# A change to a kernel

A Trainium2 kernel in raw Bass. Each change is traced through the code before it is run; then its result is given, and at the end why.

## The inputs

From the reference program:

~~~python
kernel_name = 'mk_rec_standalone_d1_rec_r8_f9ca40'
~~~

The reference program's inputs, by name, type and shape:

~~~text
r_user_idx: int32 [512]
r_context_idx: int32 [512, 3]
L0_rec_edge_index: int32 [2, 200000]
L0_rec_user_emb: float32 [12500, 32]
L0_rec_service_emb: float32 [6250, 32]
L0_rec_W1: float32 [32, 32]
L0_rec_b1: float32 [32]
L0_rec_W2: float32 [32, 32]
L0_rec_b2: float32 [32]
L0_rec_fc_W: float32 [128, 6250]
L0_rec_fc_b: float32 [6250]
~~~

## The kernel

This version passes the check below. Parts that the changes do not touch are left out, as marked.

~~~python
import concourse.bass as bass
from concourse import mybir
from contextlib import ExitStack
F32 = mybir.dt.float32
F16 = mybir.dt.float16
BF16 = mybir.dt.bfloat16
FP8 = mybir.dt.float8e4
FP8W = mybir.dt.float8e5
I32 = mybir.dt.int32
I16 = mybir.dt.int16
U8 = mybir.dt.uint8
U16 = mybir.dt.uint16
U32 = mybir.dt.uint32
ALU = mybir.AluOpType
ACT = mybir.ActivationFunctionType
AX = mybir.AxisListType
P = 128
D = 32
D3 = 3 * D
N = 6250
NH = -(-N // P)
FULL = N // P
TAIL = N - FULL * P
NP = NH * P
E = 200000
EC = E // P
ET = E - EC * P
USED = EC + 1
JH = -(-USED // P)
T = JH * P
BATCH = 512
BB = BATCH // P
CTX = 3
USERS = 12500
BANK = 512
PLO = 7
LEVELS = 15
SUBC = 1 << (LEVELS - PLO)
NS = -(-T // SUBC)
NQ2 = -(-NS * NH // P)
FRONT = 1024
GAP = P
SPAN = SUBC * P + GAP
LAST_SPAN = (T - (NS - 1) * SUBC) * P
ALL_ROWS = (NS - 1) * SPAN + LAST_SPAN
PARTS_OF = [[s for s in range(NS) if s * NH < (q + 1) * P and (s + 1) * NH > q * P] for q in range(NQ2)]
TO_ROW = max(s * NH - q * P for q in range(NQ2) for s in PARTS_OF[q])
TO_ROW_W = TO_ROW - min(s * NH - q * P for q in range(NQ2) for s in PARTS_OF[q]) + P
MAIN = USED // P * P
SIDE = EC - MAIN
WIDE = USED + P
SHORT = 12
assert NS == 7 and T - MAIN == P and USED - MAIN <= 1 << SHORT - PLO
GUARD = 1 << 29
K_DCH, K_BLK, K_DST = 21, 15, 7
PAD_KEY = GUARD | 63 << K_DCH | 63 << K_BLK
MULT = 2
LOW, HIGH, HW = 64, 100, 25
ROWS = 128
BCOL = 195
NBATCH = USED // BCOL
BUFS = 2
BMAX = USED - (NBATCH - 1) * BCOL
UNITS = 8
WORDS = HW
GC = 4
SIZES = [1, 2, 2] + [GC] * 11
NG = len(SIZES)
NW = -(-NH // GC)
PAIR = 8
BANKS = 6
SLOTS = 3
RING = 2 * GC
WORDS_BY = 96
W1_FROM, W1_EVERY = 9, 4
EARLY_UNITS = 2 * UNITS
TILES_A_STAGE, TILES_LEAD = 24, 10
FETCH_FROM, FETCH_EVERY = -14, 2
FIRST_FETCHES = {3: 3, 4: 16, 5: 28}
LAG = 3
SPILL_PARTS = 4
RUN_UP = (8, 12, 36)
AHEAD_OF = {1: 12, 3: 6}
LOADS_A_CHUNK = 4
FC_PART = 784
UNIT = 2.0 ** -9
ONE_BITS = 0x3F800000
TWOS = 0x40404040
BIT = 5
BITS = 0x01010101 << BIT
PAIR_SCALE = 2.0 ** 14
SLOT_BYTES = NH * GC * P
OH_SIDE = 100 * P
OH_HALF = 2 * OH_SIDE
TURN_AT, MIX_AT = 8, 10
U = 8
GT = -(-USED // U) * U
TURNS_G = GT // U
def float_of_bits(bits):
    import numpy as np
    return float(np.array([bits], np.int32).view(np.float32)[0])
def sort_plan():
    plan, domain = [], "T"
    for level in range(1, LEVELS + 1):
        for bit in range(level - 1, -1, -1):
            d = "T" if bit < PLO else "J"
            if d != domain:
                plan.append(("turn", level, domain))
                domain = d
            plan.append(("stage", level, bit, bit == level - 1 and level > 1, d))
    return plan
def batch_cols(n):
    return n * BCOL, (n + 1) * BCOL if n < NBATCH - 1 else USED
def chunks_of(g):
    return SIZES[g]
def first_chunk(g):
    return sum(SIZES[1:g]) if g else sum(SIZES[1:])
def fetched_before(g):
    return sum(SIZES[:g])
def group_of(b):
    return next((g for g in range(1, NG) if b < first_chunk(g) + SIZES[g]), 0)
def ring_at(g, dd):
    n = (g % 2) * GC + GC - chunks_of(g) + dd
    return n, len([k for k in range(g % 2, g, 2) if dd >= chunks_of(g) - chunks_of(k)])
def scale_of(g):
    return 2.0 ** (86 - (first_chunk(g) >> 23 - K_DCH))
def tiles_of(g):
    return NH * chunks_of(g)
def bytes_of(g):
    return -(-tiles_of(g) // 2) * 2 * P
def pairs_of(g):
    return -(-tiles_of(g) // PAIR)
def loads_of(g):
    return LOADS_A_CHUNK * chunks_of(g)
def first_half(g):
    return tiles_of(g) // 2 // PAIR * PAIR
def picks_at(g, k):
    if g < 2:
        return range(chunks_of(g + 1)) if k == (2, 0)[g] else ()
    first = 4 if g == 2 else 2
    return range(k - first, k - first + 1) if 0 <= k - first < chunks_of(g + 1) else ()
def fetch_after(g, i):
    if g in FIRST_FETCHES:
        return FIRST_FETCHES[g] + i
    return pairs_before(g - 2) + FETCH_FROM + FETCH_EVERY * i
def relative_at(g):
    return ((4, 5), (3, 6, 10, 12), (4, 7, 10, 12))[g] if g < 3 else (5, 8, 11, 14)
def pairs_before(g):
    return sum(pairs_of(k) for k in range(g))
def gcn_kernel(nc, user_idx, context_idx, edge_index, user_emb, service_emb,
               W1, b1, W2, b2, fc_W, fc_b, out):
    table = nc.dram_tensor("context_table", (NP, D), F32).ap()
    spill = nc.dram_tensor("adjacency_spill", (NG, P, SLOT_BYTES), U8).ap()
    messages = nc.dram_tensor("message_table", (NP, D), F32).ap()
    ordered = nc.dram_tensor("ordered_keys", (ALL_ROWS, 1), F32).ap()
    flag_table = nc.dram_tensor("flag_table", (P, 4), F32).ap()
    PLAN = sort_plan()
    CHUNKS = [(c, min(BANK, T - c)) for c in range(0, T, BANK)]
    NQ = len(CHUNKS)
    NCH = [(c, min(BANK, N - c)) for c in range(0, N, BANK)]
    ZC = [(c, min(16, NH - c)) for c in range(0, NH, 16)]
    ctx = ExitStack()
    with ctx:
        def sem(name):
            return ctx.enter_context(nc.semaphore(name))
        def sb(name, shape, dt):
            return ctx.enter_context(nc.sbuf_tensor(name, shape, dt))
# ... lines 168 to 198 left out
        W1b = sb("W1b", [P, P], F32)
        W2b = sb("W2b", [CTX * D, CTX * D], F32)
        bias = sb("bias", [P, D], F32)
        bias2 = sb("bias2", [CTX * D, 1], F32)
        deg = sb("deg", [P, NH], F32)
        dis = sb("dis", [P, NH], F32)
# ... lines 205 to 220 left out
        uidx = sb("uidx", [P, BB], I32)
        cidx = sb("cidx", [P, BB, CTX], I32)
        idx_f = sb("idx_f", [P, BB * (CTX + 1)], F32)
        neg_f = sb("neg_f", [P, BB * (CTX + 1)], F32)
        ucl = sb("ucl", [P, BB], I32)
        ccl = sb("ccl", [P, BB * CTX], I32)
        feat = sb("feat", [P, BB, P], F32)
        ARENA = 181888
        arena = sb("arena", [P, ARENA], U8)
        def at(offset, size, dt):
            return arena[:, offset:offset + size].bitcast(dt)
# ... lines 232 to 242 left out
        NT = NH * GC
# ... lines 244 to 254 left out
        PART_B = NH * 3 * D * 2
# ... lines 256 to 261 left out
        TB = T * 4
# ... lines 263 to 268 left out
        FREE = KEYS0 + 2 * TB
        NEXT_B = MULT * (P - 1) * 4
        same3, tails = (at(FREE + k * NEXT_B, NEXT_B, F32)[0:JH, :].rearrange("p (k q) -> p k q", k=MULT) for k in range(2))
        assert FREE + 2 * NEXT_B <= SAME0 + SLOT_BYTES
        bit4 = at(0, 4 * TB, U32).rearrange("p (k n) -> p k n", k=4)
        o = 4 * TB
        HIGH4_B = 4 * USED * 2
        high4 = at(o, HIGH4_B, BF16).rearrange("p (j n) -> p j n", j=4)
        o += HIGH4_B
        ROWS_B, COLS_B = ROWS * BMAX, P * BMAX
        rows_at, cols_at = [o, FREE], [o + ROWS_B, FREE + ROWS_B]
        SPARE = o + ROWS_B + COLS_B
        assert SPARE + 2 * WIDE * 4 + BANK * 4 <= KEYS0 and FREE + ROWS_B + COLS_B <= X0_AT
        X_T = at(SPARE + 2 * WIDE * 4, BANK * 4, F32)
        rows32 = [at(k, ROWS_B, I32).rearrange("p (k i n) -> p i k n", k=4, n=BMAX) for k in rows_at]
        rows8 = [at(k, ROWS_B, FP8).rearrange("p (w n j) -> p w n j", n=BMAX, j=4) for k in rows_at]
        cols8 = [at(k, COLS_B, FP8).rearrange("p (c n) -> p c n", n=BMAX) for k in cols_at]
        cols_pad = [at(k + HIGH * BMAX, (P - HIGH) * BMAX, I32) for k in cols_at]
        high_i = at(cols_at[1], TB, I32)
        WB = WIDE * 4
        dst_i, src_i = (at(rows_at[0] + k * WB, WB, I32) for k in range(2))
        place_c, half_c = (at(SPARE + k * WB, WB, I32) for k in range(2))
        mid_c, one_s = (at(rows_at[1] + k * WB, WB, I32) for k in range(2))
        assert 2 * WB <= ROWS_B
        iota_wide = at(rows_at[1], TO_ROW_W * 4, F32)
        block_row = y_s[:].rearrange("p k n -> p (k n)")[:, GAP:GAP + 8 * NH]
        assert TB <= HIGH * BMAX
        def wide(k):
            return at(k * GT * 4, GT * 4, F32)
        def wide3(k):
            return wide(k).rearrange("p (h f) -> p h f", f=D)
        g_lo, g_hi, g_src = wide(0), wide(1), wide(2).bitcast(I32)
        g_int = [wide(k).bitcast(I32) for k in (3, 4)]
        g_hi_wide, g_x, g_y = wide3(5), wide3(6), wide3(7)
        g_spread = [wide3(8), wide3(9)]
        o = 10 * GT * 4
        g_oh = [at(o + k * P * 4, P * 4, F32) for k in range(2)]
        o += 2 * P * 4
        g_rows = [at(o + k * D * 4, D * 4, F32) for k in range(U)]
        o += U * D * 4
        g_stage = at(o, U * 4, I32)
        o += U * 4
        g_zero = arena[0:1, o:o + BANK * 4].bitcast(F32)
        E0 = ADJ0 + SLOTS * SLOT_BYTES
        OUT_W = [2 * BANK] * 5 + [N - 10 * BANK]
        OUT_AT = [sum(OUT_W[:k]) for k in range(len(OUT_W))]
        RES_B = max(OUT_W) * 4
        res = at(E0, 4 * RES_B, F32).rearrange("p (k n) -> p k n", k=4)
        featT = at(E0 + 4 * RES_B, BATCH * 4, F32)
        xt = at(E0 + 4 * RES_B + BATCH * 4, 4 * GC * D * 4, F32).rearrange("p (k h f) -> p k h f", k=4, f=D)
        pp = [ctx.enter_context(nc.psum_tensor(f"pp{k}", [P, 2 * BANK], F32)) for k in range(3)]
        psY = ctx.enter_context(nc.psum_tensor("psY", [P, BANK], F32))
        psX = ctx.enter_context(nc.psum_tensor("psX", [P, BANK], F32))
        ps = [pp[k // 2][:, k % 2 * BANK:(k % 2 + 1) * BANK] for k in range(4)]
        bank = lambda n: pp[n % BANKS // 2][:, n % 2 * BANK:(n % 2 + 1) * BANK]
        counts_of = lambda s: psY[:, ROWS * s:ROWS * (s + 1)] if s < BB else pp[2][:, ROWS * (s - BB):ROWS * (s - BB + 1)]
        glue_ps = pp[2][:, BANK:2 * BANK]
        tables = sem("tables")
        ident_set, floats_set, bits_set = map(sem, ("ident_set", "floats_set", "bits_set"))
        dst_in, src_in, nodes_in, weights_in, heads_in, fc_in = map(sem, ("dst_in", "src_in", "nodes_in", "weights_in", "heads_in", "fc_in"))
        edges_set, consts, chain, sorted_to, front_sorted, turned, moved = map(sem, ("edges_set", "consts", "chain", "sorted_to", "front_sorted", "turned", "moved"))
        codes_set, places_set, pads_zero, words_ready, steps_ready, batch_used = map(sem, ("codes_set", "places_set", "pads_zero", "words_ready", "steps_ready", "batch_used"))
        counted, sums_set, glue_in, glue_out, root_in, root_out, dis_ready, windows = map(sem, ("counted", "sums_set", "glue_in", "glue_out", "root_in", "root_out", "dis_ready", "windows"))
        rest_ready, part_out, clamped, users_in = map(sem, ("rest_ready", "part_out", "clamped", "users_in"))
        gap_set, gap_out = map(sem, ("gap_set", "gap_out"))
        ends_turned = sem("ends_turned")
        ordered_out = [sem(f"ordered_out{k}") for k in range(NQ2)]
        follow_in, flags_set, flags_sum, bad_set = map(sem, ("follow_in", "flags_set", "flags_sum", "bad_set"))
        gat = [sem(f"gat{k}") for k in range(RING)]
        low_set = sem("low_set")
        clipped, masked, picked, fields, made1, hot_ready = map(sem, ("clipped", "masked", "picked", "fields", "made1", "hot_ready"))
        filled, evicted, y_done, y_set, x_set, x_done = map(sem, ("filled", "evicted", "y_done", "y_set", "x_set", "x_done"))
        blocks_zero, w1_turned, w1_copied, w1_done, w1_set = map(sem, ("blocks_zero", "w1_turned", "w1_copied", "w1_done", "w1_set"))
        spilled = [sem(f"spilled{k}") for k in range(SLOTS)]
        loaded = [sem(f"loaded{k}") for k in range(5)]
        y2_done, y2_read, table_ready = map(sem, ("y2_done", "y2_read", "table_ready"))
        table_out = [sem(f"table_out{k}") for k in range(4)]
        rows_in = [sem(f"rows_in{b}") for b in range(BB)]
        feat_T, feat_copied, feat_mixed, feat_ready, fc_mm, fc_read = map(sem, ("feat_T", "feat_copied", "feat_mixed", "feat_ready", "fc_mm", "fc_read"))
        stored = [sem(f"stored{k}") for k in range(4)]
        g_edges, g_set, g_parted, g_x_ready, g_table, g_staged, g_stage_free = map(sem, ("g_edges", "g_set", "g_parted", "g_x_ready", "g_table", "g_staged", "g_stage_free"))
        g_slot_free, g_spread_ready, g_mm, g_summed, g_added, g_turn, g_wide = map(sem, ("g_slot_free", "g_spread_ready", "g_mm", "g_summed", "g_added", "g_turn", "g_wide"))
        g_chain = sem("g_chain")
        g_rows_in = [sem(f"g_rows_in{k}") for k in range(U)]
        def walk(on_stage, on_turn):
            stages = turns = 0
            for n, step in enumerate(PLAN):
                if step[0] == "stage":
                    on_stage(step, n % 2, stages, turns)
                    stages += 1
                else:
                    on_turn(step, n % 2, stages, turns)
                    turns += 1
            return stages, turns
        skip = lambda *a: None
        STAGES, TURNS = walk(skip, skip)
        sorted_rows = keys[len(PLAN) % 2]
        rows = sorted_rows.rearrange("p (j t) -> p j t", t=P)
        TURN_STAGES = []
        walk(skip, lambda step, cur, stages, turns: TURN_STAGES.append(stages))
        cols_of = lambda level: T if level <= SHORT else MAIN
        pieces_of = lambda level: [(q, c, w) for q, (c, w) in enumerate(CHUNKS) if c < cols_of(level)]
        PIECES = [0]
        walk(skip, lambda step, cur, stages, turns: PIECES.append(PIECES[-1] + len(pieces_of(step[1]))))
        halves_of = lambda level, left: left == "T" or level == LEVELS or 1 << level - PLO < P
        SHORT_DONE = SHORT * (SHORT + 1) // 2
        LAST_TURN, DONE_TURN = TURNS - 1, TURNS - 2
        HIST_END = DONE_TURN - 2
        CLAMP_TURNS = (6, 8)
        def units_by(stages, turns):
            early = min(EARLY_UNITS, stages if stages <= UNITS else UNITS + (stages - UNITS) * 2 // 3)
            return early + -(-(NBATCH * UNITS - EARLY_UNITS) * min(turns, HIST_END + 1) // (HIST_END + 1))
        def words_by(stages):
            return min(NBATCH * WORDS, -(-NBATCH * WORDS * stages // WORDS_BY))
        def written_at(n):
            return next(s for s in range(STAGES) if units_by(s, sum(t < s for t in TURN_STAGES)) >= UNITS * (n + 1)
                        and words_by(s) >= WORDS * (n + 1))
        begun, free = [], 0
        for n in range(NBATCH):
            c0, c1 = batch_cols(n)
            start = max(free, written_at(n) * TILES_A_STAGE + TILES_LEAD)
            begun.append((start, c0, c1))
            free = start + c1 - c0
        tiles_by = [max([min(c1, c0 + t * TILES_A_STAGE - start) for start, c0, c1 in begun if t * TILES_A_STAGE > start] or [0])
                    for t in TURN_STAGES[:DONE_TURN + 1]]
        def room_at(turn):
            counted_then = tiles_by[turn] if 0 <= turn < len(tiles_by) else 0
            return BUFS + sum(batch_cols(n)[1] <= counted_then for n in range(NBATCH))
        def units_ready(stages, turns):
            return min(units_by(stages, turns), UNITS * room_at(min(turns, DONE_TURN + 1) - 1))
        def words_ready_by(stages, turns):
            return min(words_by(stages), WORDS * room_at(min(turns, DONE_TURN)))
        for k, counted_then in enumerate(tiles_by):
            needed = sum(c0 < counted_then for _, c0, _ in begun)
            assert units_ready(TURN_STAGES[k] - 1, k) >= UNITS * needed and words_ready_by(TURN_STAGES[k], k) >= WORDS * needed
        assert tiles_by[-1] == USED
        assert units_ready(TURN_STAGES[HIST_END], HIST_END + 1) == NBATCH * UNITS and words_ready_by(TURN_STAGES[DONE_TURN], DONE_TURN) == NBATCH * WORDS
        def dis_w(c, w):
            return dis[:, c:c + w].rearrange("p (h o) -> p h o", o=1).to_broadcast((P, w, D))
        ORDER = list(range(NG - SLOTS, NG)) + list(range(NG - SLOTS - 1, -1, -1))
        KEPT = [g % SLOTS for g in ORDER[:SLOTS]] + [3, 4]
        place2 = [KEPT[i % 5] for i in range(NG)]
        NSPILL = NG - 3
        def loads_to(i):
            return sum(loads_of(ORDER[k]) for k in range(3, i + 1) if k % 5 == i % 5)
        def adj_tile(slot, n):
            return adj8[slot][:, n // 2, :, n % 2]
        WRITTEN = [min(q for q in range(NQ2) if s in PARTS_OF[q]) for s in range(NS)]
        WRITE_SP = 3
        def write_subset(eng, s):
            w = min(SUBC, T - s * SUBC)
            eng.dma_start(ordered[s * SPAN:s * SPAN + w * P, :].rearrange("(j q t) o -> q j (t o)", q=P, t=P),
                          rows[:, s * SUBC // P:(s * SUBC + w) // P, :]).then_inc(ordered_out[WRITTEN[s]], 16)
        def write_out(eng, mine):
            out_v = out.rearrange("(p b) n -> p b n", b=BB)
            for n in range(mine, BB * len(OUT_W), 2):
                b, j = divmod(n, len(OUT_W))
                eng.wait_ge(fc_read, b * len(NCH) + sum(1 for c, w in NCH if c < OUT_AT[j] + OUT_W[j]))
                eng.dma_start(out_v[:, b, OUT_AT[j]:OUT_AT[j] + OUT_W[j]], res[:, n % 4, 0:OUT_W[j]]).then_inc(stored[n % 4], 16)
        block = ctx.enter_context(nc.Block())
        @block.sync
        def _(sp):
# ... lines 431 to 443 left out
            sp.dma_start(bias[:], b1[None, :].to_broadcast((P, D))).then_inc(weights_in, 16)
            for k in range(CTX):
                sp.dma_start(W2b[k * D:(k + 1) * D, k * D:(k + 1) * D], W2).then_inc(weights_in, 16)
                sp.dma_start(bias2[k * D:(k + 1) * D, :], b2.rearrange("(f o) -> f o", o=1)).then_inc(weights_in, 16)
# ... lines 448 to 460 left out
            BLOCKS = SUBC // P
# ... lines 462 to 478 left out
            def load_fc(slot, what):
                tile = at(adj_at[slot], N * 4, F32)
                whole = fc_W if what == 0 else fc_b[None, :].to_broadcast((P, N))
                for c in range(0, N, FC_PART):
                    w = min(FC_PART, N - c)
                    if what == 0:
                        sp.dma_start(tile[0:CTX * D, c:c + w], whole[D:P, c:c + w]).then_inc(fc_in, 16)
                        sp.dma_start(tile[CTX * D:P, c:c + w], whole[0:D, c:c + w]).then_inc(fc_in, 16)
                    else:
                        sp.dma_start(tile[:, c:c + w], whole[:, c:c + w]).then_inc(fc_in, 16)
# ... lines 489 to 498 left out
                    sp.wait_ge(y2_done, NG - 4 + k)
                    load_fc(place2[(NG + k) % 5], k)
            with sp.Else():
                sp.wait_ge(g_set, 1)
                for row, tile in ((1, g_int[0]), (0, g_src)):
                    sp.dma_start(tile[:, 0:EC], edge_index[row, 0:EC * P].rearrange("(p t) -> p t", p=P)).then_inc(g_edges, 16)
                    sp.dma_start(tile[0:ET, EC:EC + 1], edge_index[row, EC * P:E].rearrange("(p t) -> p t", t=1)).then_inc(g_edges, 16)
                for layer in range(2):
                    sp.wait_ge(g_x_ready, layer + 1)
                    sp.dma_start(messages.rearrange("(h l) f -> l h f", l=P), g_x).then_inc(g_table, 16)
                    sp.wait_ge(g_table, 16 * (layer + 1))
                sp.wait_ge(table_ready, NG)
                for k in range(2):
                    load_fc(place2[(NG + k) % 5], k)
            write_out(sp, 0)
            for k in range(4):
                sp.wait_ge(stored[k], 16 * len(range(k, BB * len(OUT_W), 4)))
        @block.gpsimd
        def _(pool):
            def iota(tile, pattern, base, mult):
                return nc.gpsimd.iota(tile, pattern=pattern, base=base, channel_multiplier=mult,
                                      allow_small_or_imprecise_dtypes=True)
            iota(iota_lo[:], [[1, P]], 0, 0)
            iota(chan_i[:], [[0, PLO]], 0, 1)
            iota(dch_i[:], [[1, NH]], 0, 0)
            iota(chan[:], [[0, 1]], 0, 1).then_inc(consts, 1)
            iota(place3[:], [[P, NQ2]], 0, 1)
            iota(bounds[:], [[NH, NS]], NH, 0)
            iota(part_no[:], [[1, NS]], 0, 0)
            iota(iota_wide, [[1, TO_ROW_W]], 0, 0)
            iota(block_row, [[0, 8], [1, NH]], 0, 0).then_inc(tables, 1)
            nc.gpsimd.memset(W1b[:], 0.0)
            nc.gpsimd.memset(W2b[:], 0.0).then_inc(blocks_zero, 1)
            nc.gpsimd.memset(y_s[0:NS - 1, 0, 0:GAP], float_of_bits(PAD_KEY)).then_inc(gap_set, 1)
            pool.wait_ge(sorted_to, 2)
            for pad in cols_pad:
                ins = nc.gpsimd.memset(pad, 0)
            ins.then_inc(pads_zero, 1)
            pool.wait_ge(clamped, 1)
            for b in range(BB):
                nc.gpsimd.indirect_dma_start(feat[:, b, CTX * D:P], None, user_emb,
                    bass.IndirectOffsetOnAxis(ap=ucl[:, b:b + 1], axis=0)).then_inc(users_in, 16)
            pool.wait_ge(windows, 1)
            pool.wait_ge(gap_out, 16)
            for g in range(NG):
                for dd in range(chunks_of(g)):
                    d = first_chunk(g) + dd
                    k, _ = ring_at(g, dd)
                    if g >= 2 and dd == 0:
                        pool.wait_ge(masked, g - 1)
                    for q in range(NQ2):
                        if g == 0:
                            pool.wait_ge(ordered_out[q], 16 * WRITTEN.count(q))
                        if g >= 3:
                            pool.wait_ge(filled, fetch_after(g, dd * NQ2 + q))
                        nc.gpsimd.indirect_dma_start(gath[:, k, q, :], None, ordered,
                            bass.IndirectOffsetOnAxis(ap=window[:, q, d:d + 1], axis=0)).then_inc(gat[k], 16)
            pool.wait_ge(bad_set, 1)
            is_bad = nc.gpsimd.value_load(bad[:], min_val=0, max_val=1)
            with pool.If(is_bad == 1):
                pool.wait_ge(x_done, NG)
                iota(g_hi_wide, [[1, NH], [0, D]], 0, 0).then_inc(g_wide, 1)
                for layer in range(2):
                    pool.wait_ge(g_table, 16 * (layer + 1))
                    with pool.Fori(0, TURNS_G) as i:
                        pool.wait_ge(g_staged, i + (1 + layer * TURNS_G))
                        for j in range(U):
                            pool.wait_ge(g_slot_free, i * U + (j + 1 + layer * GT))
                            pool.sem_inc(g_turn, 1)
                            nc.gpsimd.indirect_dma_start(g_rows[j], None, messages,
                                bass.IndirectOffsetOnAxis(ap=g_stage[:, j:j + 1], axis=0)).then_inc(g_rows_in[j], 16)
            pool.wait_ge(clamped, 2)
            for k in range(4):
                pool.wait_ge(table_out[k], 16 * len(range(k, NG, 4)))
            for b in range(BB):
                for c in range(CTX):
                    nc.gpsimd.indirect_dma_start(feat[:, b, D * c:D * (c + 1)], None, table,
                        bass.IndirectOffsetOnAxis(ap=ccl[:, b * CTX + c:b * CTX + c + 1], axis=0)).then_inc(rows_in[b], 16)
        @block.scalar
        def _(act):
            for row, tile, landed in ((1, dst_i, dst_in), (0, src_i, src_in)):
                act.dma_start(tile[P // 2:P, 0:MAIN], edge_index[row, MAIN * P // 2:MAIN * P].rearrange("(p t) -> p t", t=MAIN)).then_inc(landed, 16)
                act.dma_start(tile[:, MAIN:EC], edge_index[row, MAIN * P:EC * P].rearrange("(p t) -> p t", p=P)).then_inc(landed, 16)
            act.wait_ge(codes_set, 1)
            for j in range(4):
                ins = nc.scalar.activation(high4[:, j, :], high_i[:, 0:USED], ACT.Identity, bias=neg_place[:, j:j + 1])
            ins.then_inc(places_set, 1)
            act.wait_ge(places_set, 1)
            issued = [0]
            def copy_turned(r):
                w = min(4, NW - 4 * r)
                act.wait_ge(w1_turned, r + 1)
                nc.scalar.copy(X_T[:, 0:w * P], pp[2][:, 0:w * P]).then_inc(w1_copied, 1)
            def copy_rows(r):
                c = min(4 * GC, NH - 4 * GC * r) * D
                act.wait_ge(w1_done, r + 1)
                nc.scalar.copy(X0[:, 4 * GC * r:4 * GC * r + c // D, :].rearrange("p h f -> p (h f)"), pp[2][:, BANK:BANK + c]).then_inc(w1_set, 1)
            def steps(upto):
                while issued[0] < upto:
                    n, u = divmod(issued[0], WORDS)
                    r, late = divmod(issued[0] - W1_FROM, W1_EVERY)
                    if 0 <= r < 4 and late == 0:
                        copy_turned(r)
                    if 0 <= r < 4 and late == W1_EVERY // 2:
                        copy_rows(r)
                    c0, c1 = batch_cols(n)
                    if u == 0 and n >= BUFS:
                        act.wait_ge(batch_used, n - BUFS + 1)
                    ins = nc.scalar.activation(cols8[n % BUFS][:, 4 * u:4 * u + 4, 0:c1 - c0], high4[:, :, c0:c1], ACT.Sign,
                                               bias=neg_word[:, u:u + 1], saturate=False)
                    if u == WORDS - 1:
                        ins.then_inc(steps_ready, 1)
                    issued[0] += 1
            def on_turn(step, cur, stages, turns):
                steps(words_ready_by(stages, turns))
                dst = keys[1 - cur]
                _, level, left = step
                half = 1 << max(level + 1 - PLO - 1, 0)
                h = 1 << (level - 1 - PLO if left == "T" else PLO - 1)
                for q, c, w in pieces_of(level):
                    act.wait_ge(turned, PIECES[turns] + q + 1)
                    upper = lambda tile: tile.rearrange("p (q two h) -> p q two h", two=2, h=h)[:, :, 1, :]
                    if left == "T" or level == LEVELS or level == SHORT and c == MAIN:
                        ins = nc.scalar.copy(upper(dst[:, c:c + w]), upper(ps[q][:, 0:w]))
                    elif half < P:
                        ins = nc.scalar.activation(upper(dst[:, c:c + w]), upper(ps[q][:, 0:w]), ACT.Copy,
                                                   scale=sign[:, level - PLO:level - PLO + 1])
                    else:
                        for b in range(w // P):
                            s = -1.0 if ((c // P + b) // (half // P)) % 2 else 1.0
                            ins = nc.scalar.mul(dst[:, c + b * P:c + (b + 1) * P], ps[q][:, b * P:(b + 1) * P], s)
                    ins.then_inc(moved, 1)
                if turns == DONE_TURN:
                    act.wait_ge(counted, 1)
                    nc.scalar.copy(sums_s[:, 0:BB * ROWS], psY[:, 0:BB * ROWS])
                    nc.scalar.copy(sums_s[:, BB * ROWS:NS * ROWS], pp[2][:, 0:(NS - BB) * ROWS]).then_inc(sums_set, 1)
                    act.wait_ge(root_in, 1)
                    nc.scalar.activation(dis[:], tmp49[:], ACT.Sqrt).then_inc(root_out, 1)
            walk(skip, on_turn)
            for k in range(3):
                if k == 1:
                    act.wait_ge(sorted_to, STAGES + 1)
                    for s in range(WRITE_SP, NS - 1):
                        write_subset(act, s)
                act.wait_ge(rest_ready, k + 1)
                nc.scalar.copy(parts[0][:, :, k, :], rest if k else X0).then_inc(part_out, 1)
            act.wait_ge(low_set, 1)
            for g in range(NG):
                d, w = first_chunk(g), chunks_of(g)
                ins = nc.scalar.mul(neg_low[:, :, d:d + w], low_key[:, :, d:d + w], -scale_of(g))
            ins.then_inc(low_set, 1)
            act.wait_ge(low_set, 2)
            def relative(g, dd):
                d = first_chunk(g) + dd
                k, used = ring_at(g, dd)
                act.wait_ge(gat[k], 16 * NQ2 * (used + 1))
                for q in range(NQ2):
                    ins = nc.scalar.activation(gath[:, k, q, :], gath[:, k, q, :], ACT.Identity, bias=neg_low[:, q, d:d + 1], scale=scale_of(g))
                ins.then_inc(clipped, 1)
            def set_y(g):
                act.wait_ge(y_done, g + 1)
                if g >= 2:
                    act.wait_ge(x_set, g - 1)
                w = chunks_of(g) * D3
                nc.scalar.copy(y_s[:, g % 2, 0:w], psY[:, 0:w]).then_inc(y_set, 1)
# ... lines 664 to 685 left out
            def write_table(i, g):
                act.wait_ge(table_ready, i + 1)
                w = chunks_of(g)
                c = first_chunk(g)
                act.dma_start(table[c * P:(c + w) * P, :].rearrange("(h l) f -> l h f", l=P), xt[:, i % 4, 0:w, :]).then_inc(table_out[i % 4], 16)
# ... lines 691 to 693 left out
            with act.Else():
                for layer in range(2):
                    act.wait_ge(g_table, 16 * (layer + 1))
                    with act.Fori(0, TURNS_G) as i:
                        act.wait_ge(g_stage_free, i + (1 + layer * TURNS_G))
                        nc.scalar.copy(g_stage, g_src[:, bass.ds(i * U, U)]).then_inc(g_staged, 1)
                for g in range(NG):
                    write_table(g, g)
            write_out(act, 1)
        @block.vector
        def _(dve):
            n_chain = [0]
            def link(ins):
                n_chain[0] += 1
                ins.then_inc(chain, 1)
                dve.wait_ge(chain, n_chain[0])
            V = nc.vector
# ... lines 711 to 723 left out
            def block_constants():
# ... lines 725 to 736 left out
                link(V.tensor_tensor(past[:], over(place3, NS), under(bounds[:], NS), ALU.is_ge))
                link(V.tensor_reduce(part3[:].rearrange("p (q o) -> p q o", o=1), past[:], axis=AX.X, op=ALU.add))
                V.scalar_tensor_tensor(out=block3[:], in0=part3[:], scalar=-float(NH), in1=place3[:], op0=ALU.mult, op1=ALU.add)
                V.tensor_scalar(unused3[:], part3[:], float(NS), 63.0, ALU.is_ge, ALU.mult)
# ... lines 741 to 786 left out
            def codes(side, node, up):
                step, way_up = half_c[:, 0:USED], one_s[:, 0:USED]
                link(V.tensor_scalar(step, node[:, 0:USED], up, 63 << 23, ALU.logical_shift_left, ALU.bitwise_and))
                V.tensor_scalar(way_up, step, float(127 - 32 << 23), None, ALU.add)
                link(V.tensor_scalar(step, step, -1.0, float(127 + 31 << 23), ALU.mult, ALU.add))
                for half, word in enumerate((step, way_up)):
                    ins = V.tensor_scalar(bit4[:, 2 * side + half, 0:USED], word.bitcast(F32), 0.25, None, ALU.subtract)
                link(ins)
# ... lines 795 to 810 left out
            def histogram(upto):
                while issued[0] < upto:
                    n, u = divmod(issued[0], UNITS)
                    c0, c1 = batch_cols(n)
                    if u == 0 and n >= BUFS:
                        dve.wait_ge(batch_used, n - BUFS + 1)
                    ins = V.tensor_scalar(rows32[n % BUFS][:, u, :, 0:c1 - c0], bit4[:, :, c0:c1].bitcast(I32), abs(6 - u), TWOS,
                                          ALU.logical_shift_left if u <= 6 else ALU.arith_shift_right, ALU.bitwise_and)
                    if u == UNITS - 1:
                        ins.then_inc(words_ready, 1)
                    issued[0] += 1
            def exchange(o_low, o_high, low, high, turned_sign, low_sign=None):
                if low_sign is not None:
                    V.scalar_tensor_tensor(out=o_low, in0=low, scalar=low_sign, in1=high, op0=ALU.mult, op1=ALU.min)
                    return V.scalar_tensor_tensor(out=o_high, in0=low, scalar=low_sign, in1=high, op0=ALU.mult, op1=ALU.max)
                if turned_sign:
                    V.scalar_tensor_tensor(out=o_low, in0=high, scalar=-1.0, in1=low, op0=ALU.mult, op1=ALU.min)
                    return V.scalar_tensor_tensor(out=o_high, in0=high, scalar=-1.0, in1=low, op0=ALU.mult, op1=ALU.max)
                V.tensor_tensor(o_low, low, high, ALU.min)
                return V.tensor_tensor(o_high, low, high, ALU.max)
            def clamp_indices(part):
                lo, cnt, src, dst, size = ((0, BB, uidx[:], ucl[:], USERS), (BB, BB * CTX, cidx[:].rearrange("p b c -> p (b c)"), ccl[:], N))[part]
                dve.wait_ge(heads_in, 32)
                f, g = idx_f[:, lo:lo + cnt], neg_f[:, lo:lo + cnt]
                link(V.tensor_copy(f, src))
                link(V.tensor_scalar(g, f, 0.0, float(size), ALU.is_lt, ALU.mult))
                link(V.tensor_tensor(f, f, g, ALU.add))
                link(V.tensor_scalar(f, f, 0.0, float(size - 1), ALU.max, ALU.min))
                V.tensor_copy(dst, f).then_inc(clamped, 1)
            def glue(part):
# ... lines 841 to 843 left out
                elif part == 1:
# ... lines 845 to 847 left out
                    link(V.tensor_scalar(once[0:NH, :], psX[0:NH, 64:64 + NH], float(P), None, ALU.is_gt))
                    V.tensor_reduce(flags[0:NH, 0:1], once[0:NH, :], axis=AX.X, op=ALU.max)
                elif part == 2:
                    dve.wait_ge(glue_out, 3)
# ... lines 852 to 865 left out
            GLUE_AT = {TURN_STAGES[DONE_TURN] + d: done for d, done in ((4, (0,)), (6, (1,)), (7, (3,)), (9, (2,)), (11, (4,)), (14, (5,)))}
# ... lines 867 to 877 left out
                def columns(c0, c1, direct=False, low_sign=None):
                    sv = s[:, c0:c1].rearrange("p (q two h) -> p q two h", two=2, h=h)
                    tv = t[:, c0:c1].rearrange("p (q two h) -> p q two h", two=2, h=h)
                    lv = pp[c0 // FRONT][:, c0 % FRONT:c0 % FRONT + c1 - c0].rearrange("p (q two h) -> p q two h", two=2, h=h) if direct else sv
                    return exchange(tv[:, :, 0, :], tv[:, :, 1, way], lv[:, :, 0, :], sv[:, :, 1, way], neg, low_sign)
# ... lines 883 to 906 left out
            def on_turn(step, cur, stages, turns):
                histogram(units_ready(stages, turns + 1))
                if turns in CLAMP_TURNS:
                    dve.wait_ge(weights_in, 16 * (GC + 1 + 2 * CTX))
                    clamp_indices(CLAMP_TURNS.index(turns))
                elif turns == DONE_TURN - 1:
# ... lines 913 to 922 left out
            def less_part(k):
                dve.wait_ge(part_out, k)
                V.tensor_tensor(rest, X0 if k == 1 else rest, parts[0][:, :, k - 1, :], ALU.subtract).then_inc(rest_ready, 1)
            def flag_rows():
                link(V.tensor_tensor(same, rows[:, :, MULT:P], rows[:, :, 0:P - MULT], ALU.is_equal))
                V.scalar_tensor_tensor(out=same, in0=rows[:, :, MULT:P], scalar=pad, in1=same, op0=ALU.is_lt, op1=ALU.mult,
                                       accum_out=flags[:, 1:2]).then_inc(flags_set, 1)
            def flag_neighbours():
                dve.wait_ge(ends_turned, 1)
                first, last = (pp[2][0:JH, k * BANK:k * BANK + MULT * P].rearrange("p (k q) -> p k q", q=P) for k in range(2))
                link(V.tensor_copy(tails, last[:, :, 0:P - 1]))
                link(V.tensor_tensor(same3, tails, first[:, :, 1:P], ALU.is_equal))
                V.scalar_tensor_tensor(out=same3, in0=first[:, :, 1:P], scalar=pad, in1=same3, op0=ALU.is_lt, op1=ALU.mult,
                                       accum_out=flags[0:JH, 3:4]).then_inc(flags_set, 1)
            def flag_ends():
                dve.wait_ge(follow_in, 16 * (SUBC // P))
                link(V.tensor_tensor(same2, rows[:, :, P - MULT:P], follow, ALU.is_equal))
                V.scalar_tensor_tensor(out=same2, in0=follow, scalar=pad, in1=same2, op0=ALU.is_lt, op1=ALU.mult,
                                       accum_out=flags[:, 2:3]).then_inc(flags_set, 1)
# ... lines 942 to 946 left out
            def group_masks(g):
                w = chunks_of(g)
                k0, _ = ring_at(g, 0)
                dve.wait_ge(clipped, fetched_before(g + 1))
                if g >= 2:
                    dve.wait_ge(picked, fetched_before(g - 1))
                V.tensor_scalar(mk16[:, k0:k0 + w, :, :].rearrange("p k q t -> p (k q t)"), gath[:, k0:k0 + w, :, :].rearrange("p k q t -> p (k q t)"),
                                0.0, 32768.0, ALU.max, ALU.min).then_inc(masked, 1)
# ... lines 955 to 977 left out
            def one_hots(g, h):
                ha, nt = first_half(g), tiles_of(g)
                a, b = (0, ha) if h == 0 else (ha, nt)
                if h == 0:
                    dve.wait_ge(made1, g + 1)
                if g:
                    dve.wait_ge(filled, pairs_before(g - 1) + first_half(g - 1) // PAIR if h == 0 else pairs_before(g))
                for i in range(8):
                    shift = ALU.logical_shift_left if i <= BIT else ALU.arith_shift_right
                    V.tensor_scalar(src32[h][:, i, :, 0:b - a], bit32[:, 0:4, a:b].bitcast(I32), abs(BIT - i), BITS, shift, ALU.bitwise_and)
                    ins = V.tensor_scalar(dst32[h][:, i, :, 0:b - a], bit32[:, 4:8, a:b].bitcast(I32), abs(BIT - i), BITS, shift, ALU.bitwise_and)
                ins.then_inc(hot_ready, 1)
            def thirds_of(y, w):
                return y[:, 0:w * D3].rearrange("p (h k f) -> p h f k", k=3, f=D)
            def own(g):
                return X0[:, first_chunk(g):first_chunk(g) + chunks_of(g), :]
            def nodes_one(x, g, joined):
                c, w = first_chunk(g), chunks_of(g)
                joined(V.tensor_tensor(x, x, dis_w(c, w), ALU.mult))
                joined(V.tensor_tensor(x, x, bias[:].rearrange("p (o f) -> p o f", o=1).to_broadcast((P, w, D)), ALU.add))
                return V.scalar_tensor_tensor(out=own(g), in0=x, scalar=0.0, in1=dis_w(c, w), op0=ALU.max, op1=ALU.mult)
            def post_sum(g):
                w = chunks_of(g)
                x = xs[:, g % 2, 0:w, :]
                dve.wait_ge(y_set, g + 1)
                link(V.tensor_reduce(x, thirds_of(y_s[:, g % 2, :], w), axis=AX.X, op=ALU.add))
                link(V.scalar_tensor_tensor(out=x, in0=own(g), scalar=UNIT, in1=x, op0=ALU.mult, op1=ALU.add))
                nodes_one(x, g, link).then_inc(x_set, 1)
            def split_x(g, joined, x):
                c, w = first_chunk(g), chunks_of(g)
                for part in range(2):
                    left = x if part else own(g)
                    joined(V.tensor_copy(parts[1][:, c:c + w, part, :], left))
                    joined(V.tensor_tensor(x, left, parts[1][:, c:c + w, part, :], ALU.subtract))
                return V.tensor_copy(parts[1][:, c:c + w, 2, :], x)
            def post_split(g):
                dve.wait_ge(x_set, g + 1)
                split_x(g, link, xs[:, g % 2, 0:chunks_of(g), :]).then_inc(x_done, 1)
            def set_bad():
                dve.wait_ge(flags_sum, 32)
                link(V.tensor_reduce(worst[:], flag_row, axis=AX.X, op=ALU.max))
                V.tensor_scalar(bad[:], worst[:], 0.0, None, ALU.is_gt).then_inc(bad_set, 1)
            group_masks(0)
# ... lines 1021 to 1044 left out
            def to_table(g, x):
                V.tensor_tensor(x, x, dis_w(first_chunk(g), chunks_of(g)), ALU.mult).then_inc(table_ready, 1)
            with dve.If(is_bad == 0):
                for i, g in enumerate(ORDER):
# ... lines 1049 to 1051 left out
                    dve.wait_ge(y2_done, i + 1)
                    V.tensor_reduce(x, thirds_of(pp[i % 3], chunks_of(g)), axis=AX.X, op=ALU.add).then_inc(y2_read, 1)
                    dve.wait_ge(y2_read, i + 1)
                    link(V.scalar_tensor_tensor(out=x, in0=x, scalar=1 / UNIT, in1=own(g), op0=ALU.mult, op1=ALU.add))
                    to_table(g, x)
            with dve.Else():
# ... lines 1058 to 1071 left out
                def joined(ins):
                    n_g[0] += 1
                    ins.then_inc(g_chain, 1)
                    dve.wait_ge(g_chain, n_g[0])
                for layer in range(2):
# ... lines 1077 to 1081 left out
                    with dve.Fori(0, TURNS_G) as i:
                        for j in range(U):
                            dve.wait_ge(g_rows_in[j], i * 16 + 16 * (1 + layer * TURNS_G))
                            dve.wait_ge(g_mm, i * U + (j + 1 + layer * GT))
                            V.tensor_scalar(g_oh[j % 2], iota_lo[:], g_lo[:, bass.ds(i * U + j, 1)], None, ALU.is_equal)
                            spread = g_rows[j].rearrange("p (o f) -> p o f", o=1).to_broadcast((P, NH, D))
                            V.scalar_tensor_tensor(out=g_spread[j % 2], in0=g_hi_wide, scalar=g_hi[:, bass.ds(i * U + j, 1)], in1=spread,
                                                   op0=ALU.is_equal, op1=ALU.mult).then_inc(g_spread_ready, 1)
                            dve.wait_ge(g_spread_ready, i * U + (j + 1 + layer * GT))
# ... lines 1091 to 1110 left out
            def copy_features(b):
                dve.wait_ge(feat_T, b + 1)
                V.tensor_copy(featT[:, b * P:(b + 1) * P], psY[:, b % 2 * P:(b % 2 + 1) * P]).then_inc(feat_copied, 1)
            def mix_features(b):
                dve.wait_ge(feat_mixed, b + 1)
                V.tensor_scalar(featT[0:CTX * D, b * P:(b + 1) * P], psX[0:CTX * D, b % 2 * P:(b % 2 + 1) * P], bias2[:, 0:1], None, ALU.add).then_inc(feat_ready, 1)
            copy_features(0)
            mix_features(0)
# ... lines 1119 to 1134 left out
        def _(pe):
            MM = nc.tensor.matmul
            pe.wait_ge(ident_set, 1)
            MM(psY[:, :], zero_row[0:1, 0:P], zero_row[0:1, :], start=True, stop=False)
            pe.wait_ge(nodes_in, 32)
            pe.wait_ge(weights_in, 16 * (GC + 1 + 2 * CTX))
            for r in range(4):
                mine = range(4 * r, min(4 * r + 4, NW))
# ... lines 1143 to 1231 left out
            def pick(g, dd):
                c = chunks_of(g)
                k, _ = ring_at(g, dd)
                pe.wait_ge(masked, g + 1)
                if dd == 0 and g:
                    pe.wait_ge(fields, g)
                o = psX[:, 0:NH * c].rearrange("p (b c) -> p b c", c=c)[:, :, dd]
                for q in range(NQ2):
                    ins = MM(o, mkb[:, k, q, :], of_block[:, q, :], start=(q == 0), stop=(q == NQ2 - 1))
                ins.then_inc(picked, 1)
# ... lines 1242 to 1254 left out
            def stationary(layer, b):
                return parts[layer][:, b, :, :].rearrange("p k f -> p (k f)")
            def aggregate(g, k):
                c = chunks_of(g)
                pe.wait_ge(evicted, pairs_before(g) + k + 1)
                if k == 0 and g:
                    pe.wait_ge(y_set, g)
                for n in range(k * PAIR, min((k + 1) * PAIR, tiles_of(g))):
                    ins = spread(psY, 0, g % SLOTS, n, c)
                return ins
            def spread(tile, layer, slot, n, c):
                b, dd = divmod(n, c)
                return MM(tile[:, dd * D3:(dd + 1) * D3], adj_tile(slot, n), features(layer, b), start=(n == 0), stop=(n == NH * c - 1))
            def features(layer, b):
                return parts[layer][:, b, :, :].rearrange("p k f -> p (k f)")
            def run_up(n, tile=pp[1][:, BANK:2 * BANK]):
                for _ in range(n):
                    MM(tile[:, 0:P], ident[:], above[:], start=True, stop=True)
            pe.wait_ge(rest_ready, 3)
            run_up(RUN_UP[0])
            for dd in range(chunks_of(0)):
                pick(0, dd)
            pe.wait_ge(part_out, 3)
            run_up(RUN_UP[1])
            for g in range(NG):
                late = [(g - 1, pairs_of(g - 1) - LAG + k) for k in range(LAG)] if g else []
                mine = [(g, k) for k in range(pairs_of(g) - LAG)]
                if g in AHEAD_OF:
                    pe.wait_ge(evicted, max(pairs_before(g) - BANKS + 1, 1))
                    run_up(AHEAD_OF[g], bank(pairs_before(g)))
                for k in range(pairs_of(g)):
                    pair(g, k)
                    if k < LAG:
                        if g:
                            ins = aggregate(*late[k])
                            if k == LAG - 1:
                                ins.then_inc(y_done, 1)
                    elif k > LAG:
                        if k == LAG + 1:
                            aggregate(*mine[0])
                        aggregate(*mine[k - LAG])
                    if g + 1 < NG:
                        for dd in picks_at(g, k):
                            pick(g + 1, dd)
            g = NG - 1
            for k in range(pairs_of(g) - LAG, pairs_of(g)):
                ins = aggregate(g, k)
            ins.then_inc(y_done, 1)
            pe.wait_ge(bad_set, 1)
            is_bad = nc.tensor.value_load(bad[:], min_val=0, max_val=1)
            with pe.If(is_bad == 0):
                for i, g in enumerate(ORDER):
                    c = chunks_of(g)
                    tile = pp[i % 3]
                    if i >= 3:
                        pe.wait_ge(y2_read, i - 2)
                        pe.wait_ge(loaded[place2[i]], 16 * loads_to(i))
                    for b in range(NH):
                        if i == 0 and b == first_chunk(group_of(b)):
                            pe.wait_ge(x_done, group_of(b) + 1)
                        for dd in range(c):
                            ins = spread(tile, 1, place2[i], b * c + dd, c)
                    ins.then_inc(y2_done, 1)
                run_up(RUN_UP[2])
            with pe.Else():
                pe.wait_ge(g_set, 1)
                for layer in range(2):
                    pe.wait_ge(g_table, 16 * (layer + 1))
                    if layer == 0:
                        pe.sem_inc(g_mm, 2)
                        pe.sem_inc(g_slot_free, U)
                        pe.sem_inc(g_stage_free, 1)
                    for k, (c, w) in enumerate(ZC):
                        MM(ps[k][:, 0:w * D], g_zero[:, 0:P], g_zero[:, 0:w * D], start=True, stop=False)
                    with pe.Fori(0, TURNS_G) as i:
                        for j in range(U):
                            pe.wait_ge(g_spread_ready, i * U + (j + 1 + layer * GT))
                            for k, (c, w) in enumerate(ZC):
                                ins = MM(ps[k][:, 0:w * D], g_oh[j % 2], g_spread[j % 2][:, c:c + w, :].rearrange("p h f -> p (h f)"), start=False, stop=False)
                            ins.then_inc(g_mm, 1)
                    for k, (c, w) in enumerate(ZC):
                        ins = MM(ps[k][:, 0:w * D], g_zero[:, 0:P], g_zero[:, 0:w * D], start=False, stop=True)
                    ins.then_inc(g_summed, 1)
            fcW = at(adj_at[place2[NG % 5]], N * 4, F32)
            def turn_features(b):
                pe.wait_ge(rows_in[b], 16 * CTX)
                nc.tensor.transpose(psY[:, b % 2 * P:(b % 2 + 1) * P], feat[:, b, :], ident[:]).then_inc(feat_T, 1)
            def weigh_features(b):
                pe.wait_ge(feat_copied, b + 1)
                MM(psX[0:CTX * D, b % 2 * P:(b % 2 + 1) * P], W2b[:], featT[0:CTX * D, b * P:(b + 1) * P], start=True, stop=True).then_inc(feat_mixed, 1)
            pe.wait_ge(users_in, 16 * BB)
            turn_features(0)
            weigh_features(0)
            pe.wait_ge(fc_in, 48 * -(-N // FC_PART))
            n = 0
            for b in range(BB):
                pe.wait_ge(feat_ready, b + 1)
                for c, w in NCH:
                    if c == NCH[TURN_AT][0] and b + 1 < BB:
                        turn_features(b + 1)
                    if c == NCH[MIX_AT][0] and b + 1 < BB:
                        weigh_features(b + 1)
                    if n >= 6:
                        pe.wait_ge(fc_read, n - 5)
                    MM(bank(n)[:, 0:w], featT[:, b * P:(b + 1) * P], fcW[:, c:c + w], start=True, stop=True).then_inc(fc_mm, 1)
                    n += 1
_INS = ['r_user_idx', 'r_context_idx', 'L0_rec_edge_index', 'L0_rec_user_emb', 'L0_rec_service_emb',
        'L0_rec_W1', 'L0_rec_b1', 'L0_rec_W2', 'L0_rec_b2', 'L0_rec_fc_W', 'L0_rec_fc_b']
def kernel(**inputs):
    import numpy as _np
    import concourse.bacc as _bacc
    from concourse import mybir as _mybir
    from concourse.bass_utils import run_bass_kernel_spmd as _run
    nc = _bacc.Bacc("TRN2", target_bir_lowering=False, num_devices=1)
    arrays, args = {}, []
    for name in _INS:
        a = _np.ascontiguousarray(inputs[name])
        arrays[f"in_{name}_dram"] = a
        args.append(nc.dram_tensor(f"in_{name}_dram", a.shape, _mybir.dt.from_np(a.dtype), kind="ExternalInput").ap())
    args.append(nc.dram_tensor("out_dram", (BATCH, N), _mybir.dt.float32, kind="ExternalOutput").ap())
    gcn_kernel(nc, *args)
    r = _run(nc, [arrays], core_ids=[0])
    return r.results[0]["out_dram"]
~~~

## The check

Each version is built for the chip and then run in the instruction-level simulator with its race detector on. The run must end, and the outputs must be finite and agree with the reference within bounds. A version can fail by a data race, a semaphore race, a deadlock, NaN or inf, wrong values, a read of memory that it has not written, or a refusal by the build. The simulator fills memory that was never written with NaN and refuses most reads of bytes that still belong to an earlier tile.

## Change 1, to the kernel above

~~~diff
--- before.py
+++ after.py
@@ -80,6 +80,7 @@
 LAG = 3
 SPILL_PARTS = 4
 RUN_UP = (8, 12, 36)
+BETWEEN_ROWS = 10
 AHEAD_OF = {1: 12, 3: 6}
 LOADS_A_CHUNK = 4
 FC_PART = 784
@@ -344,6 +345,7 @@
         y2_done, y2_read, table_ready = map(sem, ("y2_done", "y2_read", "table_ready"))
         table_out = [sem(f"table_out{k}") for k in range(4)]
         rows_in = [sem(f"rows_in{b}") for b in range(BB)]
+        first_rows = [sem(f"first_rows{c}") for c in range(CTX)]
         feat_T, feat_copied, feat_mixed, feat_ready, fc_mm, fc_read = map(sem, ("feat_T", "feat_copied", "feat_mixed", "feat_ready", "fc_mm", "fc_read"))
         stored = [sem(f"stored{k}") for k in range(4)]
         g_edges, g_set, g_parted, g_x_ready, g_table, g_staged, g_stage_free = map(sem, ("g_edges", "g_set", "g_parted", "g_x_ready", "g_table", "g_staged", "g_stage_free"))
@@ -573,7 +575,7 @@
             for b in range(BB):
                 for c in range(CTX):
                     nc.gpsimd.indirect_dma_start(feat[:, b, D * c:D * (c + 1)], None, table,
-                        bass.IndirectOffsetOnAxis(ap=ccl[:, b * CTX + c:b * CTX + c + 1], axis=0)).then_inc(rows_in[b], 16)
+                        bass.IndirectOffsetOnAxis(ap=ccl[:, b * CTX + c:b * CTX + c + 1], axis=0)).then_inc(rows_in[b] if b else first_rows[c], 16)
         @block.scalar
         def _(act):
             for row, tile, landed in ((1, dst_i, dst_in), (0, src_i, src_in)):
@@ -1337,12 +1339,18 @@
                     ins.then_inc(g_summed, 1)
             fcW = at(adj_at[place2[NG % 5]], N * 4, F32)
             def turn_features(b):
-                pe.wait_ge(rows_in[b], 16 * CTX)
+                if b:
+                    pe.wait_ge(rows_in[b], 16 * CTX)
+                else:
+                    pe.wait_ge(first_rows[CTX - 1], 16)
                 nc.tensor.transpose(psY[:, b % 2 * P:(b % 2 + 1) * P], feat[:, b, :], ident[:]).then_inc(feat_T, 1)
             def weigh_features(b):
                 pe.wait_ge(feat_copied, b + 1)
                 MM(psX[0:CTX * D, b % 2 * P:(b % 2 + 1) * P], W2b[:], featT[0:CTX * D, b * P:(b + 1) * P], start=True, stop=True).then_inc(feat_mixed, 1)
             pe.wait_ge(users_in, 16 * BB)
+            for c in range(CTX - 1):
+                pe.wait_ge(first_rows[c], 16)
+                run_up(BETWEEN_ROWS)
             turn_features(0)
             weigh_features(0)
             pe.wait_ge(fc_in, 48 * -(-N // FC_PART))
~~~

### Trace

1. Hunks in order.
   - `BETWEEN_ROWS = 10` is a count.
   - `first_rows` adds CTX = 3 semaphores.
   - In the gpsimd block, the three batch-0 gathers into `feat[:, 0, 32c:32c+32]` now increment `first_rows[c]`. Batches 1 to 3 keep `rows_in[b]`.
   - `turn_features(0)` waits `first_rows[2] >= 16` instead of `rows_in[0] >= 48`.
   - Before it, for c = 0 and 1, the tensor queue waits `first_rows[c] >= 16` and runs `run_up(10)`. Each of its matmuls writes `pp[1][:, 512:640]` from `ident` and `above`.

2. Semaphore budget. The printed `sem(...)` calls are added with NQ2 = ceil(7*49/128) = 3, RING = 8, SLOTS = 3, U = 8. The total was 123 and becomes 126. The Trainium skill's overview gives 256 on the core, of which some are reserved, so room likely remains. The names `first_rows0..2` collide with no printed name.

3. Does the transpose still wait for every byte of `feat[:, 0, :]`? Columns 96:128 come from the user gathers, and `pe.wait_ge(users_in, 16 * BB)` asks 64 = 4*16. Columns 0:32 wait on `first_rows[0] >= 16`, 32:64 on `first_rows[1] >= 16`, 64:96 on `first_rows[2] >= 16` inside `turn_features(0)`. The first two waits stand earlier on the same queue. The wait on index 2 is for the third gather; the loop's two waits supply the rest.

4. Can a wait be met by the wrong increments? Each `first_rows[c]` receives exactly one DMA of 16, and the wait is for 16, the full count. For b = 1, `rows_in[1]` gets 3*16 = 48 and the wait is `16 * CTX` = 48; b = 3 is the same. `rows_in[0]` is now neither incremented nor waited on in printed lines. `turn_features` is called with 0 once, and from the fc loop with b + 1 = 1, 2, 3, so the `else` arm runs once.

5. Liveness. The gathers are outside any branch and are issued for c = 0, 1, 2 after `clamped >= 2` and the four `table_out` waits. None of these depends on `feat_T` or a later tensor instruction. Both new waits are therefore reached by increments in either branch of `is_bad`.

6. Which bank does the warm-up write, and who may still read it? `pp[1][:, BANK:2*BANK]` is the second bank of pp[1]. In the second layer the last group is i = 13, tile `pp[13 % 3]` = pp[1]. That is a suspicious match. Its `spread` writes columns up to 4*96 = 384, and DVE reads `thirds_of(pp[1], 4)`, columns 0:384. Those lie in the first bank; 512:640 is another. The skill's PSUM page makes a collision one of the same bank and quadrant, so that read is clear. It is also over by then: `y2_read` precedes `to_table`, whose `table_ready` is waited by `write_table`, then `table_out`, then the gather, then `first_rows[0]`.

7. The other branch. There `ps[3]` is exactly pp[1]'s second bank, accumulated and closed with `stop=True`. The DVE lines that read the sums are left out (1091 to 1110). The sums have to be consumed before the final `table_ready`, and the same chain through `table_out` and `first_rows[0]` orders the warm-up after that. The earlier sums were closed with `stop=True`, so the fresh matmuls, which use `start=True, stop=True`, cut no open group.

8. After the warm-up, `bank(3)` is written by the fourth fc matmul on the same engine, with `start=True`. Matmuls complete in program order, and the first reader of that bank waits on `fc_mm`. The 20 warm-up results are read by nobody. psY and psX, used by `turn_features` and `weigh_features`, are other banks.

9. Operands. `run_up` is defined earlier in the same tensor function, with `tile` bound there. `ident` is read afterwards by the transposes, so it has to stay intact. The definition of `above` is left out; the printed `run_up(RUN_UP[2])` already reads it after the last y2 matmul, beside the fc loads. The new reads come later. The DVE writes of `featT` follow `feat_T`, hence follow them. The fc outputs into `res` follow `fc_mm`. Shapes 128x128 fit one bank.

10. Weighing. No wait was lost: the old 48 is replaced by three separate 16s, all ahead of the transpose. The riskiest new access is the warm-up write into pp[1]'s second bank, closed by `pe.wait_ge(first_rows[c], 16)` and the bank split of step 6. The unseen home of `above` is the small residue. The forecast is a pass.

Verdict before the run: it passes the check (chance of passing: 95 in 100).

### Result

The version passed the check. It also gave the right result on a Trainium2 chip.

## Why change 1 passed

A near version failed with a semaphore race:

~~~text
SemaphoreRace: PE (I-15718) waits for semaphore $186 rows_in0 >= 16, which can be met by Pool (I-1230) (incremented it to 16) and also by Pool (I-1236) (incremented it to 48): on hardware the wait may pass after either.
~~~

From that version to this one:

~~~diff
--- before.py
+++ after.py
@@ -346,4 +346,5 @@
         table_out = [sem(f"table_out{k}") for k in range(4)]
         rows_in = [sem(f"rows_in{b}") for b in range(BB)]
+        first_rows = [sem(f"first_rows{c}") for c in range(CTX)]
         feat_T, feat_copied, feat_mixed, feat_ready, fc_mm, fc_read = map(sem, ("feat_T", "feat_copied", "feat_mixed", "feat_ready", "fc_mm", "fc_read"))
         stored = [sem(f"stored{k}") for k in range(4)]
@@ -575,5 +576,5 @@
                 for c in range(CTX):
                     nc.gpsimd.indirect_dma_start(feat[:, b, D * c:D * (c + 1)], None, table,
-                        bass.IndirectOffsetOnAxis(ap=ccl[:, b * CTX + c:b * CTX + c + 1], axis=0)).then_inc(rows_in[b], 16)
+                        bass.IndirectOffsetOnAxis(ap=ccl[:, b * CTX + c:b * CTX + c + 1], axis=0)).then_inc(rows_in[b] if b else first_rows[c], 16)
         @block.scalar
         def _(act):
@@ -1339,5 +1340,8 @@
             fcW = at(adj_at[place2[NG % 5]], N * 4, F32)
             def turn_features(b):
-                pe.wait_ge(rows_in[b], 16 * CTX)
+                if b:
+                    pe.wait_ge(rows_in[b], 16 * CTX)
+                else:
+                    pe.wait_ge(first_rows[CTX - 1], 16)
                 nc.tensor.transpose(psY[:, b % 2 * P:(b % 2 + 1) * P], feat[:, b, :], ident[:]).then_inc(feat_T, 1)
             def weigh_features(b):
@@ -1345,6 +1349,6 @@
                 MM(psX[0:CTX * D, b % 2 * P:(b % 2 + 1) * P], W2b[:], featT[0:CTX * D, b * P:(b + 1) * P], start=True, stop=True).then_inc(feat_mixed, 1)
             pe.wait_ge(users_in, 16 * BB)
-            for c in range(1, CTX):
-                pe.wait_ge(rows_in[0], 16 * c)
+            for c in range(CTX - 1):
+                pe.wait_ge(first_rows[c], 16)
                 run_up(BETWEEN_ROWS)
             turn_features(0)
~~~

The weak point is the new early wait. The tensor queue now pauses for each batch-0 gather separately, to put `run_up(BETWEEN_ROWS)` between them. The near version did this with `pe.wait_ge(rows_in[0], 16 * c)` on a semaphore that all three gathers raised. Its message says `rows_in0 >= 16` can be met by Pool I-1230, which brought it to 16, and also by I-1236, which brought it to 48. Three DMAs in flight therefore shared one count, and a partial value named none of them.

The DMA skill page gives the reason: each DMA's 16 comes from engines that finish independently, so two DMAs can fill one threshold together. Here `.then_inc(rows_in[b] if b else first_rows[c], 16)` gives each gather its own semaphore, and each wait asks for that DMA's full 16.

Splitting could have lost cover for the transpose. `pe.wait_ge(first_rows[c], 16)` for c = 0 and 1, then `pe.wait_ge(first_rows[CTX - 1], 16)`, cover columns 0:96 of `feat[:, 0, :]`, and `users_in` covers 96:128. Batches 1 to 3 still wait for 48, the total of all three gathers, which no partial count reaches.

The trace in hindsight. The forecast was right. Steps 3 and 4 decided it: one DMA and one full wait per semaphore, all before the transpose. Step 6 is false where it says of the last group "`spread` writes columns up to 4*96 = 384" and "`thirds_of(pp[1], 4)`": `ORDER` ends with group 0, `SIZES[0]` is 1, so both cover columns 0:96. Its finding of separate banks stands. The semaphore total of 123, then 126, recounts correctly, as does `bank(3)` in step 8. Step 7 rested on left-out vector lines for the fallback branch, and step 9 on the unseen `above`. The pass supports `above` on the path that ran; whether the fallback branch ran is not shown.

To carry over. When a wait on several DMAs' shared total is split into earlier waits, check that each wait has its own semaphore and asks for the full total of the DMAs that raise it, unless the increments that an earlier wait does not count are ordered after that wait or after the increments it counts, and that the separate waits together cover every byte the consumer reads.
